# A change to a kernel

A Trainium2 kernel in raw Bass. Each change is traced through the code before it is run; then its result is given, and at the end why.

## The inputs

The reference program's inputs, by name, type and shape:

~~~text
L0_attn_x: float32 [4, 2048, 512]
L0_attn_input_weights: float32 [512, 512]
L0_attn_xis: float32 [512]
L0_attn_proj_matrix: float32 [512, 512]
L0_ffn_router_w: float32 [512, 64]
L0_ffn_gate_w: float32 [64, 512, 256]
L0_ffn_up_w: float32 [64, 512, 256]
L0_ffn_down_w: float32 [64, 256, 512]
L0_ffn_shared_gate_w: float32 [512, 256]
L0_ffn_shared_up_w: float32 [512, 256]
L0_ffn_shared_down_w: float32 [256, 512]
~~~

## The kernel

This version passes the check below. Parts that the changes do not touch are left out, as marked.

~~~python
from contextlib import ExitStack
import concourse.bass as bass
from concourse import mybir
ALU = mybir.AluOpType
ACT = mybir.ActivationFunctionType
F32 = mybir.dt.float32
F32R = mybir.dt.float32r
BF16 = mybir.dt.bfloat16
I32 = mybir.dt.int32
U32 = mybir.dt.uint32
AX_X = mybir.AxisListType.X
P = 128
H = 512
HB = H // P
TOKENS = 8192
GROUP = 512
J = GROUP // P
GROUPS = TOKENS // GROUP
# ... lines 19 to 24 left out
CB = CAP // P
I = 256
IB = I // P
SCALE = 2.5
EPS = 1e-5
RSQRT_SEED = 0x5F3759DF
# ... lines 31 to 36 stand in the diff
BLOCKS = TOKENS // P
CHUNK = 4
CHUNKS = E // CHUNK
E_COLS = [slice(48, 48 + CAP), slice(32, 32 + CAP)]
class Turn:
    def __init__(self, i, b, odd=0):
        self.i, self.b, self.odd = i, b, odd
        self.n = 2 * i + b
        self.q = 2 * odd + b
    def next(self):
        return Turn(self.i, 1, self.odd) if self.b == 0 else Turn(self.i + 1, 0, 1 - self.odd)
    def prev(self):
        return Turn(self.i, 0, self.odd) if self.b == 1 else Turn(self.i - 1, 1, 1 - self.odd)
def turn(n):
    return Turn(n // 2, n % 2, n // 2 % 2)
def four(i, k):
    return Turn(i + k // 2, k % 2, 1 - k // 2)
def at_least(eng, sem, value):
    if not (isinstance(value, int) and value <= 0):
        eng.wait_ge(sem, value)
def build(nc, x, iw, xis, proj, router_w, gate_w, up_w, down_w, sgate_w, sup_w, sdown_w, out):
    with ExitStack() as ctx:
        def sb(name, shape, dt=F32):
            return ctx.enter_context(nc.sbuf_tensor(name, shape, dt))
        def ps(name, shape):
            return ctx.enter_context(nc.psum_tensor(name, shape, F32))
        def sem(name):
            return ctx.enter_context(nc.semaphore(name))
        rows = nc.dram_tensor("rows", [TOKENS + SPARE, ROW], F32).ap()
        counts_d = nc.dram_tensor("counts_d", [E, 1 + BLOCKS, P], BF16).ap()
        proj_hi = sb("proj_hi", [P, HB, H], F32R)
        proj_lo = sb("proj_lo", [P, HB, H], F32R)
        wt_hi = sb("wt_hi", [P, HB, H], F32R)
        wt_lo = sb("wt_lo", [P, HB, H], F32R)
        sgu_hi = sb("sgu_hi", [P, GU], F32R)
        sgu_lo = sb("sgu_lo", [P, GU], F32R)
# ... lines 73 to 77 left out
        feat_hi = sb("feat_hi", [P, HB, GROUP], F32R)
# ... lines 79 to 94 left out
        ab2 = sb("ab2", [P, HB])
        less = sb("less", [P, 2, HB])
        less_r = sb("less_r", [P, 2, HB], F32R)
# ... lines 98 to 104 stand in the diff
        pool_sink2 = sb("pool_sink2", [P, 1])
        pool_sink3 = sb("pool_sink3", [P, 1])
        stats = sb("stats", [P, J, 6])
        mean_var = sb("mean_var", [P, J, 2])
        var_eps = sb("var_eps", [P, J])
        rstd = sb("rstd", [P, J])
        rstd2 = sb("rstd2", [P, J])
        iw_sums = sb("iw_sums", [P, 2, HB])
        iw_sums_r = sb("iw_sums_r", [P, 2, HB], F32R)
        iw_sums3 = sb("iw_sums3", [P, HB, 2, 3])
        iw_row = sb("iw_row", [6, H], F32R)
        feat = sb("feat", [P, 2, GROUP])
        gate_t = sb("gate_t", [P, GROUP])
# ... lines 118 to 121 left out
        outs = [sb(f"outs{b}", [P, 2, H]) for b in range(2)]
# ... lines 123 to 141 left out
        slot_token = sb("slot_token", [P, CHUNK, CB])
        slot_spare = sb("slot_spare", [P, CHUNK, CB])
        raw = [sb(f"raw{b}", [P, GU + DN]) for b in range(2)]
# ... lines 145 to 150 stand in the diff
        square = hid
        iw_raw = raw[1][:, 0:HB * (H + 1)].rearrange("p (c d) -> p c d", c=HB)
        shared_raw = raw[0][:, 0:GU].rearrange("p (m h i) -> p m h i", m=2, h=HB)
# ... lines 154 to 156 left out
        xe = [xbuf[b][:].rearrange("p j h -> p (j h)")[:, 0:CB * ROW].rearrange("p (c h) -> p c h", c=CB)
# ... lines 158 to 160 left out
        egu_raw = [raw[b][:, 0:GU].rearrange("p (a q i) -> p a i q", q=P, i=IB) for b in range(2)]
        edn_hi = [sdn_hi[:, :], feat_hi[:, 0:IB, :].rearrange("p a b -> p (a b)")]
# ... lines 163 to 171 left out
        ptr_e = ptr[:].rearrange("p a b -> p (a b)").rearrange("p (h c) -> p h c", h=HB)
# ... lines 173 to 175 left out
        pads_made = sem("pads_made")
        proj_copied = sem("proj_copied")
# ... lines 178 to 182 left out
        proj_loaded = [sem(f"proj_loaded{half}") for half in range(2)]
        iw_loaded = [sem(f"iw_loaded{half}") for half in range(2)]
        router_loaded = sem("router_loaded")
# ... lines 186 to 193 left out
        shared_loaded = sem("shared_loaded")
# ... lines 195 to 202 left out
        moments_made = sem("moments_made")
        xn_made = sem("xn_made")
        norm_made = sem("norm_made")
# ... lines 206 to 211 stand in the diff
        xt_hi_made = sem("xt_hi_made")
        xt_lo_made = sem("xt_lo_made")
        dot_done = sem("dot_done")
# ... lines 215 to 243 left out
        gu_loaded = [sem(f"gu_loaded{b}") for b in range(2)]
# ... lines 245 to 260 left out
        down_done = sem("down_done")
        e_out_made = sem("e_out_made")
        added = sem("added")
# ... lines 264 to 269 stand in the diff
        counts_groups = counts_d[:, 1:, :].rearrange("e (g q j) t -> g j e q t", q=2, j=2)
        chunks_own = counts_d[:, 1:, :].rearrange("(n c) b t -> n b c t", c=CHUNK)
        chunks_prev = counts_d.rearrange("(n c) b t -> n b c t", c=CHUNK)
        block = ctx.enter_context(nc.Block())
        @block.sync
        def _(sp):
            def load_x(g):
                sp.dma_start(xbuf[g.b][:], x_groups[g.n]).then_inc(x_loaded[g.b], 16)
            def load_x_quads(g):
# ... lines 279 to 294 stand in the diff
                sp.dma_start(raw[b][:, GU:].rearrange("p (c h) -> p c h", c=IB),
# ... lines 296 to 312 stand in the diff
            def store_counts(g):
                sp.wait_ge(counts_made, g.n + 1)
                for j in range(2):
                    sp.dma_start(counts_groups[g.n, j], counts[g.b][j * E:(j + 1) * E]).then_inc(
                        counts_stored[g.b], 16)
            def load_chunk(n):
                at_least(sp, past_made, n)
                sp.dma_start(counts_own[:], chunks_own[n]).then_inc(chunk_loaded, 16)
                sp.dma_start(counts_prev[:], chunks_prev[n]).then_inc(chunk_loaded, 16)
            def load_residual(g):
                for a in range(2):
                    at_least(sp, out_stored[a], 16 * g.n)
                    sp.dma_start(outs[a][:], x_halves[g.n, a]).then_inc(residual_loaded[a], 16)
            def store_out(g, a):
                sp.wait_ge(out_free, 2 + J * g.n + 2 * a + 2)
# ... lines 328 to 344 stand in the diff
                sp.wait_ge(quad_turned, 2 * (GROUPS - 2))
                load_gate_up(1, gate_w[1], up_w[1])
                load_down(1, down_w[1])
                sp.wait_ge(xt_lo_made, 2 * (GROUPS + 2))
                load_gate_up(0, gate_w[0], up_w[0])
                load_down(0, down_w[0])
                store_out(g, 0)
                store_w(nxt)
                store_counts(nxt)
                store_out(g, 1)
# ... lines 355 to 368 stand in the diff
            load_shared_down(0)
            sp.wait_ge(consts_made, 1)
            sp.dma_start(counts_d[:, 0, :], no_count[:]).then_inc(table_made, 16)
            for c in range(SPARE // P):
                at = slice(TOKENS + c * P, TOKENS + (c + 1) * P)
                sp.dma_start(rows[at, :], zeros).then_inc(table_made, 16)
                sp.dma_start(out[at, :], zeros[:, 0:H]).then_inc(table_made, 16)
# ... lines 376 to 385 left out
            group(turn(0), first=True)
            group(turn(1))
            with sp.Fori(1, GROUPS // 2 - 1) as i:
                for b in range(2):
                    group(Turn(i, b))
            before_last_group(turn(GROUPS - 2))
            load_residual(turn(GROUPS - 1))
            for b in range(2):
                sp.wait_ge(counts_stored[b], 32 * GROUPS // 2)
            load_chunk(0)
            load_chunk(1)
            store_out(turn(GROUPS - 1), 0)
# ... lines 398 to 400 left out
            store_out(turn(GROUPS - 1), 1)
# ... lines 402 to 420 left out
        def _(act):
            copy = ACT.Copy
            def features(s, r, hi, scale=None):
                act.wait_ge(dot_done, HB * s + r + 1)
                at_least(act, feat_lo_made, HB * s + r - 1)
                act.activation(feat[:, r % 2], pmm[r % 2], ACT.Exp, scale=ab[:, r:r + 1]).then_inc(exp_done, 1)
                act.wait_ge(exp_done, HB * s + r + 1)
                if scale is None:
                    act.activation(hi[:, r, :], feat[:, r % 2], copy).then_inc(feat_hi_made, 1)
                else:
                    act.activation(hi[:, r, :], feat[:, r % 2], copy, scale=scale).then_inc(feat_hi_made, 1)
            def hidden(g, i):
                act.wait_ge(gate_done, IB * g.n + i + 1)
                at_least(act, hid_made, IB * g.n + i)
                act.activation(gate_t[:], pmm[0], ACT.Tanh, scale=0.5).then_inc(tanh_done, 1)
# ... lines 436 to 438 left out
            def copy_logits(g):
                act.wait_ge(logits_t_done, g.n + 1)
                at_least(act, chosen_made, g.n)
# ... lines 442 to 446 left out
            def hi_half(n, half, dst, psum=ptr):
                act.wait_ge(turned, 2 * n + half + 1)
                act.activation(dst[:, 2 * half:2 * half + 2, :], psum[:], copy).then_inc(xt_hi_made, 1)
            def hi_quad(g, half):
                act.wait_ge(quad_turned, 2 * (g.n - 2) + half + 1)
                act.wait_ge(up_done, IB * (g.n - 1))
                at = slice(2 * half, 2 * half + 2)
# ... lines 454 to 462 left out
                    ins.then_inc(signs_summed, 1)
            def group(g, first=False, last=False):
# ... lines 465 to 476 stand in the diff
                if first:
                    hi_half(nxt.n + 2, 1, xt_hi[nxt.b])
                hidden_hi(g, 0)
                if last:
                    sum_signs(0)
                else:
                    copy_logits(nxt)
                    exp_logits(nxt)
                hidden(g, 1)
                hidden_hi(g, 1)
                if last:
                    sum_signs(1)
# ... lines 489 to 495 stand in the diff
                    act.wait_ge(iw_norm_made, r)
            hi_half(0, 0, proj_hi, ptr)
            hi_half(0, 1, proj_hi, pmm2)
# ... lines 499 to 505 stand in the diff
            act.activation(less_row[:], ppos[0:6, :], copy).then_inc(less_row_made, 1)
            act.wait_ge(iw_sums_turned, 1)
            act.activation(iw_row[:], ppos[0:6, :], copy).then_inc(iw_row_made, 1)
            act.wait_ge(router_less_made, 1)
            act.activation(router[:, :, 0:E], router_raw, copy).then_inc(router_hi_made, 1)
            act.wait_ge(ab2_made, 1)
            features(0, 0, wt_hi, scale=ab2[:, 0:1])
            features(0, 1, wt_hi, scale=ab2[:, 1:2])
            features(0, 2, wt_hi, scale=ab2[:, 2:3])
            for half in range(2):
                hi_half(2, half, xt_hi[0], (pout2, ptr)[half])
            act.wait_ge(shared_less_made, 1)
            act.activation(sgu_hi[:], raw[0][:, 0:GU], copy).then_inc(shared_hi_made, 1)
            features(0, 3, wt_hi, scale=ab2[:, 3:4])
# ... lines 520 to 522 left out
            act.activation(sdn_hi[:], raw[0][:, GU:], copy).then_inc(shared_hi_made, 1)
            group(turn(0), first=True)
            group(turn(1))
            with act.Fori(1, GROUPS // 2 - 1) as i:
                for b in range(2):
                    group(Turn(i, b))
            group(turn(GROUPS - 2))
            group(turn(GROUPS - 1), last=True)
            def gate_up_hi(e):
                act.wait_ge(gu_loaded[e.b], 32 * (e.i + 1))
                act.activation(egu_hi[e.b].rearrange("p (a i q) -> p a i q", i=IB, q=P), egu_raw[e.b],
                               copy).then_inc(egu_hi_made, 1)
            def down_hi(e):
                act.wait_ge(dn_loaded[e.b], 16 * (e.i + (2 if e.b == 0 else 1)))
                act.activation(edn_hi[e.b], raw[e.b][:, GU:], copy).then_inc(edn_hi_made, 1)
            def e_turned_hi(e):
                act.wait_ge(e_turned, e.n + 1)
                act.activation(xt_hi[e.b][:, :, E_COLS[e.b]], ptr_e, copy).then_inc(e_xt_hi_made, 1)
            def e_silu(e):
                act.wait_ge(e_gate_done, e.n + 1)
                at_least(act, e_hid_made, e.n)
                act.activation(gate_t[:], pmm[0], ACT.Silu).then_inc(silu_done, 1)
# ... lines 545 to 569 left out
            act.wait_ge(up_done, IB * GROUPS)
# ... lines 571 to 573 left out
            for b in range(2):
                act.wait_ge(out_stored[b], 16 * GROUPS)
# ... lines 576 to 584 left out
        def _(dve):
            steps = [0]
            def step(ins, base=0, apart=False):
                ins.then_inc(vec_step, 1)
                steps[0] += 1
                dve.wait_ge(vec_step, base + steps[0])
                if apart:
                    dve.memset(wait_carrier[:], 0.0)
            def split(values, rounded, three, lo, made):
# ... lines 594 to 598 left out
                dve.tensor_tensor(at[:, :, :, lo], values[:], rounded[:].bitcast(F32), ALU.subtract).then_inc(made, 1)
            def less_first(dst, source, first):
                return dve.tensor_tensor(dst, source, first, ALU.subtract)
            def lo_half(n, half, hi, lo, psum=ptr):
                dve.wait_ge(xt_hi_made, 2 * n + half + 1)
                at = slice(2 * half, 2 * half + 2)
                dve.tensor_tensor(lo[:, at, :], psum[:], hi[:, at, :].bitcast(F32), ALU.subtract).then_inc(
                    xt_lo_made, 1)
            def turn_quad(g, half):
                dve.wait_ge(quad_loaded, 16 * HB * (g.n - 1))
                at_least(dve, xt_hi_made, 2 * (g.n - 1 + 2) + 2)
                at = slice(2 * half, 2 * half + 2)
                dve.transpose(xt_whole[:, at, :].rearrange("p c (k i) -> p c k i", i=SQ),
                              quad_blocks[:, at]).then_inc(quad_turned, 1)
            def lo_quad(g, half):
                dve.wait_ge(xt_hi_made, 2 * (g.n + 2) + half + 1)
                at = slice(2 * half, 2 * half + 2)
                dve.tensor_tensor(xt_lo[g.b][:, at, :], xt_whole[:, at, :], xt_hi[g.b][:, at, :].bitcast(F32),
                                  ALU.subtract).then_inc(xt_lo_made, 1)
            def features_lo(s, r, hi, lo, scale=1.0):
                dve.wait_ge(feat_hi_made, HB * s + r + 1)
                if isinstance(scale, float):
                    ins = dve.tensor_tensor(lo[:, r, :], feat[:, r % 2], hi[:, r, :].bitcast(F32), ALU.subtract)
                else:
                    ins = dve.scalar_tensor_tensor(out=lo[:, r, :], in0=feat[:, r % 2], scalar=scale,
                                                   in1=hi[:, r, :].bitcast(F32), op0=ALU.mult,
                                                   op1=ALU.subtract)
                ins.then_inc(feat_lo_made, 1)
            def moments(g):
                dve.wait_ge(x_loaded[g.b], 16 + 16 * (P // SQ) * g.i)
                for j in range(J):
                    ins = dve.bn_stats(stats[:, j, :], xbuf[g.b][:, j, :])
                ins.then_inc(moments_made, 1)
            def deviations(g, base):
                dve.wait_ge(moments_made, g.n + 1)
                dve.memset(wait_carrier[:], 0.0)
                for j in range(J):
                    ins = dve.bn_aggr(mean_var[:, j, :], stats[:, j, :])
                step(ins, base)
                step(dve.tensor_scalar(var_eps[:], mean_var[:, :, 1], EPS, None, ALU.add), base)
                step(dve.tensor_scalar(rstd2[:].bitcast(I32), var_eps[:].bitcast(I32), 1, None,
                                       ALU.arith_shift_right), base)
                step(dve.tensor_scalar(rstd[:].bitcast(I32), rstd2[:].bitcast(I32), -1.0,
                                       float(RSQRT_SEED), ALU.mult, ALU.add), base)
                for _ in range(3):
                    step(dve.tensor_tensor(rstd2[:], rstd[:], rstd[:], ALU.mult), base)
                    step(dve.scalar_tensor_tensor(out=rstd2[:], in0=rstd2[:], scalar=-0.5, in1=var_eps[:],
                                                  op0=ALU.mult, op1=ALU.mult), base)
                    step(dve.scalar_tensor_tensor(out=rstd[:], in0=rstd2[:], scalar=1.5, in1=rstd[:],
                                                  op0=ALU.add, op1=ALU.mult), base)
# ... lines 649 to 665 stand in the diff
                step(dve.reciprocal(score[:], expn[:]), base)
            def best_in_group(base):
                step(dve.tensor_reduce(gmax[:], score[:].rearrange("p j (g e) -> p (j g) e", e=EG), AX_X,
                                       ALU.max), base)
            def rank_groups(base):
                other = gmax[:].unsqueeze(2).to_broadcast([P, J, RG, RG])
                own = gmax[:].unsqueeze(3).to_broadcast([P, J, RG, RG])
                dve.tensor_tensor(beats[:, :, :, 0:RG], other, own, ALU.is_gt)
                step(dve.tensor_tensor(beats[:, :, :, RG:], other, own, ALU.is_equal), base)
                step(dve.tensor_tensor(beats[:, :, :, RG:], beats[:, :, :, RG:],
                                       lower[:].unsqueeze(1).to_broadcast([P, J, RG, RG]), ALU.mult), base)
                step(dve.tensor_reduce(rank[:], beats[:].rearrange("p j g o -> p (j g) o"), AX_X, ALU.add), base)
            def choose(g, base):
                step(dve.scalar_tensor_tensor(
                    out=masked[:].rearrange("p j (g e) -> p (j g) e", e=EG),
                    in0=rank[:].unsqueeze(2).to_broadcast([P, J * RG, EG]), scalar=float(TOP_GROUPS),
                    in1=score[:].rearrange("p j (g e) -> p (j g) e", e=EG), op0=ALU.is_lt, op1=ALU.mult), base,
# ... lines 683 to 690 left out
            def weigh(g, base):
                step(dve.tensor_reduce(wsum[:], top[:], AX_X, ALU.add), base)
                step(dve.tensor_scalar(wsum[:], wsum[:], 1e-9, None, ALU.max), base)
                step(dve.reciprocal(wsum[:], wsum[:]), base)
                at_least(dve, w_stored, 16 * g.n)
                step(dve.scalar_tensor_tensor(out=weight[:], in0=taken[:], scalar=0.0, in1=masked[:],
                                              op0=ALU.is_lt, op1=ALU.mult), base)
                dve.scalar_tensor_tensor(out=weight[:], in0=weight[:], scalar=SCALE,
                                         in1=wsum[:].unsqueeze(2).to_broadcast([P, J, E]),
                                         op0=ALU.mult, op1=ALU.mult).then_inc(w_made, 1)
# ... lines 701 to 705 left out
            def pass_blocks(n):
# ... lines 707 to 710 left out
                dve.tensor_tensor(past[:], slot_row[:].unsqueeze(1).to_broadcast([1 + BLOCKS, CHUNK, CAP]),
                                  counts_prev[:, :, P - 1:P].to_broadcast([1 + BLOCKS, CHUNK, CAP]),
                                  ALU.is_ge).then_inc(past_made, 1)
            def slot_tokens(n):
                for q in range(2):
                    dve.wait_ge(signs_summed, 2 * n + q + 1)
                    at = slice(2 * q, 2 * q + 2)
                    dve.scalar_tensor_tensor(out=slot_token[:, at, :], in0=sign_sum[:, at, :], scalar=0.5,
                                             in1=plook[q][:, :, :, P - 1], op0=ALU.mult,
                                             op1=ALU.add).then_inc(token_made, 1)
                dve.wait_ge(token_made, 2 * n + 2)
                dve.scalar_tensor_tensor(out=slot_spare[:], in0=slot_token[:], scalar=float(TOKENS),
                                         in1=slot_id[:], op0=ALU.is_ge, op1=ALU.mult).then_inc(spare_made, 1)
                dve.wait_ge(spare_made, n + 1)
                dve.tensor_tensor(slot_cols[:, bass.ds(CHUNK * CB * n, CHUNK * CB)],
                                  slot_token[:].rearrange("p e c -> p (e c)"),
                                  slot_spare[:].rearrange("p e c -> p (e c)"), ALU.add).then_inc(slot_cols_made, 1)
            def hidden(g, i, base):
                dve.wait_ge(tanh_done, IB * g.n + i + 1)
                step(dve.scalar_tensor_tensor(out=gate_a[:], in0=gate_t[:], scalar=1.0, in1=pmm[0],
                                              op0=ALU.add, op1=ALU.mult), base)
                dve.wait_ge(up_done, IB * g.n + i + 1)
                at_least(dve, hid_hi_made, IB * g.n + i)
                dve.scalar_tensor_tensor(out=hid[:], in0=gate_a[:], scalar=0.5, in1=pmm[1],
                                         op0=ALU.mult, op1=ALU.mult).then_inc(hid_made, 1)
            def hidden_lo(g, i):
                dve.wait_ge(hid_hi_made, IB * g.n + i + 1)
                dve.tensor_tensor(shid_lo[:, i, :], hid[:], shid_hi[:, i, :].bitcast(F32),
                                  ALU.subtract).then_inc(hid_lo_made, 1)
            def output(g, j):
# ... lines 741 to 743 left out
                dve.tensor_tensor(tile, pout[j % 2], tile, ALU.add).then_inc(out_free, 1)
            def group(g, base, before_last=False, last=False):
                nxt = g.next()
# ... lines 747 to 766 stand in the diff
                if not last:
                    scores(nxt, base)
                    best_in_group(base)
                    rank_groups(base)
                hidden(g, 1, base)
                if not last:
                    choose(nxt, base)
                hidden_lo(g, 1)
                if last:
                    slot_tokens(0)
                    pass_blocks(1)
                else:
                    weigh(nxt, base)
                output(g, 0)
                output(g, 1)
                if not last:
                    count(nxt)
                if last:
                    gate_up_lo(turn(0))
                    slot_tokens(1)
                elif not before_last:
# ... lines 788 to 790 left out
                if last:
# ... lines 792 to 794 left out
            def gate_up_lo(e):
                dve.wait_ge(egu_hi_made, e.n + 1)
                dve.tensor_tensor(egu_lo[e.b].rearrange("p (a i q) -> p a i q", i=IB, q=P), egu_raw[e.b],
# ... lines 798 to 818 stand in the diff
                lo_half(0, half, proj_hi, proj_lo, (ptr, pmm2)[half])
# ... lines 820 to 830 stand in the diff
            deviations(turn(0), 0)
            normalise(turn(0), 0)
# ... lines 833 to 839 stand in the diff
            dve.tensor_tensor(router[:, :, E:], router_raw, router[:, :, 0:E].bitcast(F32),
                              ALU.subtract).then_inc(router_made, 1)
            features_lo(0, 2, wt_hi, wt_lo, scale=ab2[:, 2:3])
            for half in range(2):
                lo_half(2, half, xt_hi[0], xt_lo[0], (pout2, ptr)[half])
            features_lo(0, 3, wt_hi, wt_lo, scale=ab2[:, 3:4])
            moments(turn(1))
# ... lines 847 to 849 left out
            def first_group(g, base):
                nxt = g.next()
                features_lo(1, 0, feat_hi, feat_lo)
                normalise(nxt, base)
                features_lo(1, 1, feat_hi, feat_lo)
                best_in_group(base)
                rank_groups(base)
                features_lo(1, 2, feat_hi, feat_lo)
                features_lo(1, 3, feat_hi, feat_lo)
                lo_half(nxt.n + 2, 0, xt_hi[nxt.b], xt_lo[nxt.b])
                choose(g, base)
                weigh(g, base)
                lo_half(nxt.n + 2, 1, xt_hi[nxt.b], xt_lo[nxt.b])
                moments(Turn(g.i + 1, g.b))
# ... lines 864 to 884 left out
            def down_lo(e):
                dve.wait_ge(edn_hi_made, e.n + 1)
                dve.tensor_tensor(edn_lo[e.b], raw[e.b][:, GU:], edn_hi[e.b].bitcast(F32),
                                  ALU.subtract).then_inc(edn_lo_made, 1)
            def slot_weights(e):
                at_least(dve, e_out_made, CB * (e.n - 3))
                dve.tensor_copy(slot_w[e.q][:].unsqueeze(2), xe[e.b][:, :, bass.ds(H + e.n, 1)]).then_inc(
                    slot_w_made, 1)
            def e_turned_lo(e):
                dve.wait_ge(e_xt_hi_made, e.n + 1)
                slot_weights(e)
                dve.tensor_tensor(xt_lo[e.b][:, :, E_COLS[e.b]], ptr_e, xt_hi[e.b][:, :, E_COLS[e.b]].bitcast(F32),
                                  ALU.subtract).then_inc(e_xt_lo_made, 1)
            def e_hidden(e):
# ... lines 899 to 902 left out
                dve.tensor_tensor(hid[:], gate_t[:], pmm[1], ALU.mult).then_inc(e_hid_made, 1)
            def e_hidden_lo(e):
                dve.wait_ge(e_hid_hi_made, e.n + 1)
                dve.tensor_tensor(hid_lo[:, e.b].rearrange("p a b -> p (a b)"), hid[:],
                                  hid_hi[:, e.b].rearrange("p a b -> p (a b)").bitcast(F32),
                                  ALU.subtract).then_inc(e_hid_lo_made, 1)
            def stage(e, next_rows=True, next_weights=True, look=None):
# ... lines 910 to 916 left out
                if look is not None:
                    look[0](look[1])
            e_turned_lo(turn(0))
            output(turn(GROUPS - 1), 3)
# ... lines 921 to 929 left out
        @block.tensor
        def _(pe):
            def products(psum, pairs, first=True, final=True):
                for n, (lh, ll, rh, rl) in enumerate(pairs):
                    pe.matmul(psum, lh, rh, start=first and n == 0, stop=False)
                    pe.matmul(psum, lh, rl, start=False, stop=False)
                    ins = pe.matmul(psum, ll, rh, start=False, stop=final and n == len(pairs) - 1)
                return ins
            def turn_half(n, src, half, psum=ptr, free=None):
# ... lines 939 to 945 stand in the diff
                for c in range(HB):
                    ins = pe.transpose(ppos[0:6, c * P:(c + 1) * P], small[:, c].rearrange("p t k -> p (t k)"),
                                       ident[:])
                return ins
            def projected(r, hi, lo, blocks=range(HB), final=False):
                at = slice(r * P, (r + 1) * P)
                return products(pmm[r % 2], [(proj_hi[:, d, at], proj_lo[:, d, at], hi[:, d, :], lo[:, d, :])
                                             for d in blocks], first=0 in blocks, final=final)
# ... lines 954 to 956 left out
            def dense_dots(g, blocks=range(HB)):
                pe.wait_ge(xt_lo_made, 2 * (g.n + 2) + 2)
                for r in blocks:
                    if r < 2:
                        at_least(pe, hid_made, IB * g.n)
                    pe.wait_ge(exp_done, HB * (g.n + 1) + r - 1)
                    projected(r, xt_hi[g.b], xt_lo[g.b], final=True).then_inc(dot_done, 1)
            def shared_products(g, i, m, blocks=range(HB)):
                if 0 not in blocks:
                    pass
                elif i == 0:
# ... lines 968 to 971 left out
                at = [slice(m * HB * I + h * I + i * P, m * HB * I + h * I + (i + 1) * P) for h in range(HB)]
                ins = products(pmm[m], [(sgu_hi[:, at[h]], sgu_lo[:, at[h]], xt_hi[g.b][:, h, :],
                                         xt_lo[g.b][:, h, :]) for h in blocks],
                               first=0 in blocks, final=final)
# ... lines 976 to 1015 left out
            def shared_down(g, j):
                at = slice(j * P, (j + 1) * P)
                pe.wait_ge(hid_lo_made, IB * (g.n + 1))
                products(pout[j % 2], [(shid_hi[:, i, at], shid_lo[:, i, at], sdn_hi[:, i * H:(i + 1) * H],
                                           sdn_lo[:, i * H:(i + 1) * H]) for i in range(IB)],
                         first=False).then_inc(out_done, 1)
# ... lines 1022 to 1024 left out
            def group(g):
                nxt = g.next()
                first = isinstance(g.n, int) and g.n == 0
                dense_dots(g, range(1 if first else 0, HB))
                if first:
                    pe.wait_ge(xn_made, nxt.n + 1)
                    pe.wait_ge(norm_made, nxt.n + 1)
# ... lines 1032 to 1040 left out
                fold_logits(nxt)
# ... lines 1042 to 1045 left out
                if first:
# ... lines 1047 to 1049 left out
                count(nxt)
                output(g, 2)
                output(g, 3)
            def last_group(g):
# ... lines 1054 to 1056 left out
                pe.wait_ge(expn_made, GROUPS)
# ... lines 1058 to 1070 left out
            pe.wait_ge(proj_copied, 2)
            turn_half(0, xn, 0, free=0)
            turn_half(0, xn, 1, psum=pmm2, free=0)
            pe.wait_ge(less_made, 1)
            turn_six(less3).then_inc(less_turned, 1)
            for half in range(2):
                pe.wait_ge(iw_loaded[half], 16)
            pe.wait_ge(pads_made, 1)
            turn_half(1, iw_raw, 0, psum=pout2, free=0)
            turn_half(1, iw_raw, 1, free=1)
            pe.wait_ge(xt_lo_made, 3)
            projected(0, xt_hi[1], xt_lo[1], (0, 1))
            pe.wait_ge(xt_lo_made, 4)
# ... lines 1084 to 1091 left out
            for r in range(2, HB):
                pe.wait_ge(exp_done, r - 1)
                if r == HB - 1:
                    pe.wait_ge(xn_made, 1)
                    pe.wait_ge(norm_made, 1)
                    turn_half(2, xn, 0, psum=pout2, free=3)
                    turn_half(2, xn, 1, free=4)
# ... lines 1099 to 1107 left out
            with pe.Fori(1, GROUPS // 2 - 1) as i:
                for b in range(2):
                    group(Turn(i, b))
            group(turn(GROUPS - 2))
            last_group(turn(GROUPS - 1))
            def e_turn(e):
                pe.wait_ge(gathered[e.b], 16 * CB * (e.i + 1))
# ... lines 1115 to 1121 stand in the diff
                pe.wait_ge(e_xt_lo_made, e.n + 1)
                pe.wait_ge(egu_lo_made, e.n + 1)
                at_least(pe, e_hid_made, e.n)
                for m in parts:
                    for i in range(IB):
                        at = [slice(m * HB * I + h * I + i * P, m * HB * I + h * I + (i + 1) * P)
# ... lines 1128 to 1132 left out
            def e_down(e):
                pe.wait_ge(e_hid_lo_made, e.n + 1)
                pe.wait_ge(edn_lo_made, e.n + 1)
                for c in range(CB):
                    at_least(pe, e_out_made, CB * (e.n - 1) + c + 1)
                    at = slice(c * P, (c + 1) * P)
                    products(pout[c], [
                        (hid_hi[:, e.b, i, at], hid_lo[:, e.b, i, at], edn_hi[e.b][:, i * H:(i + 1) * H],
                         edn_lo[e.b][:, i * H:(i + 1) * H]) for i in range(IB)]).then_inc(down_done, 1)
            e_turn(turn(0))
            shared_down(turn(GROUPS - 1), 3)
# ... lines 1144 to 1146 left out
            pe.wait_ge(out_free, 2 + J * GROUPS)
# ... lines 1148 to 1166 left out
        def _(pool):
            steps = [0]
            def step(ins):
                ins.then_inc(pool_step, 1)
                steps[0] += 1
# ... lines 1172 to 1207 left out
            pool.tensor_tensor(sgu_lo[:], raw[0][:, 0:GU], sgu_hi[:].bitcast(F32), ALU.subtract).then_inc(
                shared_lo_made, 1)
            pool.wait_ge(shared_hi_made, 2)
            pool.tensor_tensor(sdn_lo[:], raw[0][:, GU:], sdn_hi[:].bitcast(F32), ALU.subtract).then_inc(
                shared_lo_made, 1)
            pool.wait_ge(table_made, 16 * (1 + 2 * SPARE // P))
            last_row = pool.to_reg(TOKENS + SPARE - 1)
            with pool.Fori(0, GROUPS // 2) as i:
                for b in range(2):
                    g = Turn(i, b)
                    pool.wait_ge(chosen_made, g.n + 1)
                    for j in range(J):
                        at_least(pool, earlier_made, J * g.n + j)
                        after = earlier[b][:, j + 1, :] if j < J - 1 else earlier[1 - b][:, 0, :]
                        pool.tensor_tensor(after, earlier[b][:, j, :], chosen[:, j, :], ALU.add).then_inc(
                            earlier_made, 1)
            def gather(e):
                for c in range(CB):
                    at = CB * e.n + c
                    pool.indirect_dma_start(
                        out=xe[e.b][:, c, :], out_offset=None, in_=rows,
                        in_offset=bass.IndirectOffsetOnAxis(ap=slot_cols[:, at:at + 1], axis=0),
                        bounds_check=last_row, oob_is_err=True).then_inc(gathered[e.b], 16)
            def add_rows(e):
                at_least(pool, added, 16 * CB * e.n)
                for c in range(CB):
                    at = CB * e.n + c
                    pool.wait_ge(e_out_made, at + 1)
                    pool.indirect_dma_start(
                        out=out, out_offset=bass.IndirectOffsetOnAxis(ap=slot_cols[:, at:at + 1], axis=0),
# ... lines 1238 to 1244 stand in the diff
                    pool.wait_ge(slot_cols_made, n // CHUNK + 1)
                if n >= 2:
                    pool.wait_ge(slot_w_made, n - 1)
                gather(turn(n))
                if n == 3:
                    for b in range(2):
                        pool.wait_ge(out_stored[b], 16 * GROUPS)
# ... lines 1252 to 1259 left out
def kernel(**inputs):
# ... lines 1261 to 1270 left out
    args.append(nc.dram_tensor("out_0_dram", (TOKENS + SPARE, H), _mybir.dt.from_np(_np.dtype("float32")),
# ... lines 1272 to 1274 left out
    return r.results[0]["out_0_dram"][:TOKENS].reshape(4, 2048, H)
~~~

## The check

Each version is built for the chip and then run in the instruction-level simulator with its race detector on. The run must end, and the outputs must be finite and agree with the reference within bounds. A version can fail by a data race, a semaphore race, a deadlock, NaN or inf, wrong values, a read of memory that it has not written, or a refusal by the build. The simulator fills memory that was never written with NaN and refuses most reads of bytes that still belong to an earlier tile.

## Change 1, to the kernel above

~~~diff
--- before.py
+++ after.py
@@ -31,6 +31,8 @@
 SLOTS = E * CAP
 SPARE = CAP
 SQ = 32
+XN_STD = 64
+XN_QUAD = 16 * (HB + P // SQ)
 ROW = H + E
 GU = 2 * HB * I
 DN = IB * H
@@ -98,7 +100,8 @@
         less3 = sb("less3", [P, HB, 2, 3])
         less_row = sb("less_row", [6, H], F32R)
         xbuf = [sb(f"xbuf{b}", [P, J, H]) for b in range(2)]
-        xn = sb("xn", [P, J, H + 1])
+        xn = sb("xn", [P, J, H])
+        xn_first = sb("xn_first", [P, J])
         wait_carrier = sb("wait_carrier", [P, 1])
         pool_carrier = sb("pool_carrier", [P, 1])
         pool_sink = sb("pool_sink", [P, 1])
@@ -145,6 +148,7 @@
         slot_cols = sb("slot_cols", [P, E * CB], U32)
         slot_w = [sb(f"slot_w{q}", [P, CB]) for q in range(4)]
         router_raw = gate_a[:, 0:HB * E].rearrange("p (c e) -> p c e", c=HB)
+        xn_quarters = xn[:].rearrange("p j h -> p (j h)").rearrange("p (b j c) -> p b j c", b=HB, j=J)
         quad = raw[1][:, 0:J * H]
         quad_blocks = quad.rearrange("p (k i c) -> p c k i", i=SQ, c=HB)
         xt_whole = raw[0][:, 0:HB * GROUP].rearrange("p (c t) -> p c t", c=HB)
@@ -206,6 +210,7 @@
         xn_stored = sem("xn_stored")
         quad_loaded = sem("quad_loaded")
         quad_turned = sem("quad_turned")
+        first_kept = sem("first_kept")
         w_made = sem("w_made")
         w_stored = sem("w_stored")
         turned = sem("turned")
@@ -264,6 +269,7 @@
         x_groups = x.rearrange("b s h -> (b s) h").rearrange("(g j p) h -> g p j h", j=J, p=P)
         x_halves = x.rearrange("b s h -> (b s) h").rearrange("(g a j p) h -> g a p j h", a=2, j=2, p=P)
         x_quads = x.rearrange("b s h -> (b s) h").rearrange("(g q j t) h -> g q t j h", q=P // SQ, j=J, t=SQ)
+        rows_squares = rows[0:TOKENS, :].rearrange("(g k t) h -> g t k h", k=J * P // SQ, t=SQ)
         rows_quads = rows[0:TOKENS, :].rearrange("(g q j t) h -> g q t j h", q=P // SQ, j=J, t=SQ)
         rows_groups = rows[0:TOKENS, :].rearrange("(g j p) h -> g p j h", j=J, p=P)
         out_halves = out[0:TOKENS, :].rearrange("(g a j p) h -> g a p j h", a=2, j=2, p=P)
@@ -279,16 +285,12 @@
                 for q in range(P // SQ):
                     sp.dma_start(xbuf[g.b][q:P:P // SQ], x_quads[g.n, q]).then_inc(x_loaded[g.b], 16)
             def load_gate_up(b, gate, up):
-                sp.dma_start(raw[b][:, 0:GU // 2], gate.rearrange("(p c) i -> p (c i)", p=P)).then_inc(
-                    gu_loaded[b], 16)
-                sp.dma_start(raw[b][:, GU // 2:GU], up.rearrange("(p c) i -> p (c i)", p=P)).then_inc(
-                    gu_loaded[b], 16)
-            def load_shifted(place, source, loaded):
-                full = (P - 1) * HB
-                sp.dma_start(place[0:P - 1], source[1:1 + full].rearrange("(p c) n -> p c n", c=HB)).then_inc(loaded, 16)
-                sp.dma_start(place[P - 1:P, 0:HB - 1], source[1 + full:].rearrange("(p c) n -> p c n", p=1)).then_inc(
-                    loaded, 16)
-                sp.dma_start(place[P - 1:P, HB - 1], source[0:1]).then_inc(loaded, 16)
+                sp.dma_start(raw[b][:, 0:GU // 2].rearrange("p (c i) -> p c i", c=HB),
+                             gate.rearrange("(c p) i -> p c i", p=P)).then_inc(gu_loaded[b], 16)
+                sp.dma_start(raw[b][:, GU // 2:GU].rearrange("p (c i) -> p c i", c=HB),
+                             up.rearrange("(c p) i -> p c i", p=P)).then_inc(gu_loaded[b], 16)
+            def load_rows(place, source, loaded):
+                sp.dma_start(place, source.rearrange("(p c) n -> p c n", p=P)).then_inc(loaded, 16)
             def load_down(b, down):
                 sp.dma_start(raw[b][:, GU:], down.rearrange("(p c) h -> p (c h)", p=P)).then_inc(dn_loaded[b], 16)
             def load_shared_down(b):
@@ -296,17 +298,27 @@
                              sdown_w.rearrange("(c p) h -> p c h", p=P)).then_inc(dn_loaded[b], 16)
             def store_xn(g):
                 sp.wait_ge(xn_made, g.n + 1)
-                sp.dma_start(rows_groups[g.n][:, :, 0:H], xn[:, :, 0:H]).then_inc(xn_stored, 16)
+                sp.dma_start(rows_groups[g.n][:, :, 1:H], xn[:, :, 1:]).then_inc(xn_stored, 16)
+                sp.wait_ge(first_kept, g.n + 1)
+                sp.dma_start(rows_groups[g.n][:, :, 0:1], xn_first[:].unsqueeze(2),
+                             allow_slow_non_contiguous=True).then_inc(xn_stored, 16)
             def load_quad(g):
                 sp.wait_ge(xn_made, g.n + 1)
                 sp.wait_ge(norm_made, g.n + 1)
                 at_least(sp, quad_turned, 2 * (g.n - 2))
+                sp.wait_ge(xn_stored, XN_STD + XN_QUAD * (g.n - 2))
                 for b in range(HB):
-                    sp.dma_start(quad[b * SQ:(b + 1) * SQ, :], xn[:, :, 1 + b * P:1 + (b + 1) * P]).then_inc(
-                        quad_loaded, 16)
+                    sp.dma_start(quad[b * SQ:(b + 1) * SQ, :], xn_quarters[:, b]).then_inc(quad_loaded, 16)
             def store_xn_quads(g):
+                sp.wait_ge(quad_loaded, 16 * HB * (g.n - 1))
+                for b in range(HB):
+                    at = slice(1 if b == 0 else 0, P)
+                    sp.dma_start(rows_squares[g.n][:, :, b * P + at.start:(b + 1) * P],
+                                 quad[b * SQ:(b + 1) * SQ, :].rearrange("p (k c) -> p k c", c=P)[:, :, at]).then_inc(
+                        xn_stored, 16)
                 for q in range(P // SQ):
-                    sp.dma_start(rows_quads[g.n, q][:, :, 0:H], xn[q:P:P // SQ, :, 0:H]).then_inc(xn_stored, 16)
+                    sp.dma_start(rows_quads[g.n, q][:, :, 0:1], xn_first[q:P:P // SQ].unsqueeze(2),
+                                 allow_slow_non_contiguous=True).then_inc(xn_stored, 16)
             def store_w(g):
                 sp.wait_ge(w_made, g.n + 1)
                 sp.dma_start(rows_groups[g.n][:, :, H:ROW], weight[:]).then_inc(w_stored, 16)
@@ -328,17 +340,17 @@
                 sp.dma_start(out_halves[g.n, a], outs[a][:]).then_inc(out_stored[a], 16)
             def group(g, first=False):
                 nxt, later = g.next(), Turn(g.i + 1, g.b)
-                load_residual(g)
                 if first:
                     store_xn(nxt)
                 else:
                     load_x_quads(later)
+                load_residual(g)
                 store_out(g, 0)
                 store_w(nxt)
                 store_counts(nxt)
                 load_quad(later)
+                store_out(g, 1)
                 store_xn_quads(later)
-                store_out(g, 1)
             def before_last_group(g):
                 nxt = g.next()
                 load_residual(g)
@@ -355,14 +367,16 @@
             sp.dma_start(xis_row[:], xis.rearrange("(c p) -> c p", p=P)).then_inc(xis_loaded, 16)
             for source, place, loaded in ((proj, xbuf[1], proj_loaded), (iw, iw_raw, iw_loaded)):
                 for half in range(2):
-                    at = slice(half * (H // 2 + 1), (H // 2 + 1, H)[half])
+                    at = slice(1 if half == 0 and source is iw else half * H // 2, (half + 1) * H // 2)
                     sp.dma_start(place[:, :, at], source.rearrange("(c p) d -> p c d", p=P)[:, :, at]).then_inc(
                         loaded[half], 16)
+            sp.dma_start(iw_raw[:, :, H:], iw.rearrange("(c p) d -> p c d", p=P)[:, :, 0:1],
+                         allow_slow_non_contiguous=True).then_inc(iw_loaded[1], 16)
             load_x(turn(0))
-            load_shifted(router_raw, router_w, router_loaded)
+            load_rows(router_raw, router_w, router_loaded)
             sp.dma_start(router_first, router_w[0:1, :].to_broadcast([P, E])).then_inc(router_loaded, 16)
-            load_shifted(shared_raw[:, 0], sgate_w, shared_loaded)
-            load_shifted(shared_raw[:, 1], sup_w, shared_loaded)
+            load_rows(shared_raw[:, 0], sgate_w, shared_loaded)
+            load_rows(shared_raw[:, 1], sup_w, shared_loaded)
             for m, source in enumerate((sgate_w, sup_w)):
                 sp.dma_start(shared_first[:, m], source[0:1, :].to_broadcast([P, I])).then_inc(
                     shared_loaded, 16)
@@ -465,12 +479,12 @@
                 nxt = g.next()
                 features(1 + g.n, 0, feat_hi)
                 features(1 + g.n, 1, feat_hi)
+                features(1 + g.n, 2, feat_hi)
                 if not first and not last:
                     hi_quad(nxt, 0)
-                features(1 + g.n, 2, feat_hi)
+                features(1 + g.n, 3, feat_hi)
                 if not first and not last:
                     hi_quad(nxt, 1)
-                features(1 + g.n, 3, feat_hi)
                 if first:
                     hi_half(nxt.n + 2, 0, xt_hi[nxt.b])
                 hidden(g, 0)
@@ -489,7 +503,7 @@
             act.wait_ge(ab_made, 1)
             act.activation(ab2[:], ab[:], ACT.Exp, scale=2.0).then_inc(ab2_exp, 1)
             def square_sum(r):
-                ins = act.activation(square[:] if r % 2 == 0 else gate_t[:], iw_raw[:, r, 0:H], ACT.Square,
+                ins = act.activation(square[:] if r % 2 == 0 else gate_t[:], iw_raw[:, r, 1:], ACT.Square,
                                      accum_out=iw_sums[:, 0, r:r + 1])
                 if r >= 1:
                     ins.then_inc(iw_norm_made, 1)
@@ -499,7 +513,7 @@
             for half in range(2):
                 hi_half(1, half, xt_hi[1], (pout2, ptr)[half])
             for half in range(2):
-                act.wait_ge(iw_loaded[half], 16)
+                act.wait_ge(iw_loaded[half], 16 * (half + 1))
             for r in range(HB):
                 square_sum(r)
             act.wait_ge(less_turned, 1)
@@ -649,17 +663,26 @@
             def normalise(g, base):
                 if isinstance(g.n, int) and g.n <= 2:
                     dve.wait_ge(turned, 2 * (g.n + 2))
-                    at_least(dve, xn_stored, 16 * g.n)
+                    at_least(dve, xn_stored, 32 * g.n)
                 else:
                     dve.wait_ge(quad_loaded, 16 * HB * (g.n - 2))
-                    dve.wait_ge(xn_stored, 32 + 16 * (P // SQ) * (g.n - 2))
+                    dve.wait_ge(xn_stored, XN_STD + XN_QUAD * (g.n - 2))
+                std = isinstance(g.n, int) and g.n < 2
+                first = xn[:, :, 0] if std else xn_quarters[:, 0, :, 0]
                 for j in range(J):
-                    ins = dve.tensor_scalar(xn[:, j, 0:H], xbuf[g.b][:, j, :], mean_var[:, j, 0:1],
-                                            rstd[:, j:j + 1], ALU.subtract, ALU.mult)
+                    if std:
+                        ins = dve.tensor_scalar(xn[:, j], xbuf[g.b][:, j, :], mean_var[:, j, 0:1], rstd[:, j:j + 1],
+                                                ALU.subtract, ALU.mult)
+                    else:
+                        ins = dve.tensor_scalar(xn_quarters[:, :, j], xbuf[g.b][:, j, :].rearrange(
+                            "p (b c) -> p b c", b=HB), mean_var[:, j, 0:1], rstd[:, j:j + 1], ALU.subtract, ALU.mult)
                 ins.then_inc(xn_made, 1)
                 step(dve.tensor_tensor(rstd2[:], rstd[:], rstd[:], ALU.mult), base)
-                dve.scalar_tensor_tensor(out=xn[:, :, H], in0=mean_var[:, :, 1], scalar=float(H),
-                                         in1=rstd2[:], op0=ALU.mult, op1=ALU.mult).then_inc(norm_made, 1)
+                dve.wait_ge(xn_made, g.n + 1)
+                dve.tensor_copy(xn_first[:], first).then_inc(first_kept, 1)
+                dve.wait_ge(first_kept, g.n + 1)
+                dve.scalar_tensor_tensor(out=first, in0=mean_var[:, :, 1], scalar=float(H), in1=rstd2[:],
+                                         op0=ALU.mult, op1=ALU.mult).then_inc(norm_made, 1)
             def scores(g, base):
                 dve.wait_ge(expn_made, g.n + 1)
                 step(dve.tensor_scalar(expn[:], expn[:], 1.0, None, ALU.add), base)
@@ -747,20 +770,21 @@
                 features_lo(1 + g.n, 0, feat_hi, feat_lo)
                 if not last:
                     turn_quad(nxt, 0)
-                    turn_quad(nxt, 1)
                 features_lo(1 + g.n, 1, feat_hi, feat_lo)
                 if not last:
-                    lo_quad(nxt, 0)
+                    turn_quad(nxt, 1)
                 features_lo(1 + g.n, 2, feat_hi, feat_lo)
                 if not last:
-                    lo_quad(nxt, 1)
+                    lo_quad(nxt, 0)
                 features_lo(1 + g.n, 3, feat_hi, feat_lo)
                 if last:
                     pass_blocks(0)
-                elif not before_last:
-                    moments(Turn(g.i + 1, g.b))
+                else:
+                    lo_quad(nxt, 1)
                 hidden(g, 0, base)
                 hidden_lo(g, 0)
+                if not last and not before_last:
+                    moments(Turn(g.i + 1, g.b))
                 outputs(g, base, before_last, last)
             def outputs(g, base, before_last=False, last=False):
                 nxt, later = g.next(), Turn(g.i + 1, g.b)
@@ -798,21 +822,21 @@
                                   egu_hi[e.b].bitcast(F32).rearrange("p (a i q) -> p a i q", i=IB, q=P),
                                   ALU.subtract).then_inc(egu_lo_made, 1)
             dve.memset(wait_carrier[:], 0.0).then_inc(out_free, 2)
-            dve.memset(iw_raw[:, :, H], 0.0).then_inc(pads_made, 1)
+            dve.memset(iw_raw[:, :, 0], 0.0).then_inc(pads_made, 1)
             dve.wait_ge(xis_turned, 1)
             dve.tensor_copy(ab[:], ppos[:, 0:HB]).then_inc(ab_made, 1)
             dve.wait_ge(ab_made, 1)
             step(dve.tensor_scalar(less[:, 0], ab[:], -0.5, None, ALU.mult))
-            dve.tensor_copy(xn[:, :, H], less[:, 0])
+            dve.tensor_copy(xn[:, :, 0], less[:, 0])
             dve.wait_ge(ab2_exp, 1)
             dve.tensor_scalar(ab2[:], ab2[:], 1.0 / H, None, ALU.mult).then_inc(ab2_made, 1)
             dve.wait_ge(proj_loaded[0], 16)
             dve.tensor_copy(less[:, 1], xbuf[1][:, :, 0])
-            less_first(xn[:, :, 1:H // 2 + 1], xbuf[1][:, :, 1:H // 2 + 1],
+            less_first(xn[:, :, 1:H // 2], xbuf[1][:, :, 1:H // 2],
+                       xbuf[1][:, :, 0:1].to_broadcast([P, HB, H // 2 - 1])).then_inc(proj_copied, 1)
+            dve.wait_ge(proj_loaded[1], 16)
+            less_first(xn[:, :, H // 2:], xbuf[1][:, :, H // 2:],
                        xbuf[1][:, :, 0:1].to_broadcast([P, HB, H // 2])).then_inc(proj_copied, 1)
-            dve.wait_ge(proj_loaded[1], 16)
-            less_first(xn[:, :, H // 2 + 1:H], xbuf[1][:, :, H // 2 + 1:H],
-                       xbuf[1][:, :, 0:1].to_broadcast([P, HB, H // 2 - 1])).then_inc(proj_copied, 1)
             dve.wait_ge(proj_copied, 2)
             split(less, less_r, less3, 1, less_made)
             for half in range(2):
@@ -820,11 +844,11 @@
             for half in range(2):
                 lo_half(1, half, xt_hi[1], xt_lo[1], (pout2, ptr)[half])
             for half in range(2):
-                dve.wait_ge(iw_loaded[half], 16)
-            step(dve.tensor_reduce(iw_sums[:, 1], iw_raw[:, :, 0:H], AX_X, ALU.add))
+                dve.wait_ge(iw_loaded[half], 16 * (half + 1))
+            step(dve.tensor_reduce(iw_sums[:, 1], iw_raw[:, :, 1:], AX_X, ALU.add))
             dve.wait_ge(iw_norm_made, HB - 1)
             split(iw_sums, iw_sums_r, iw_sums3, 2, iw_sums_made)
-            dve.wait_ge(router_loaded, 64)
+            dve.wait_ge(router_loaded, 32)
             less_first(router_raw, router_raw, router_first.unsqueeze(1).to_broadcast([P, HB, E])).then_inc(
                 router_less_made, 1)
             moments(turn(0))
@@ -833,7 +857,7 @@
             dve.wait_ge(ab2_made, 1)
             features_lo(0, 0, wt_hi, wt_lo, scale=ab2[:, 0:1])
             features_lo(0, 1, wt_hi, wt_lo, scale=ab2[:, 1:2])
-            dve.wait_ge(shared_loaded, 128)
+            dve.wait_ge(shared_loaded, 64)
             less_first(shared_raw, shared_raw, shared_first.unsqueeze(2).to_broadcast([P, 2, HB, I])).then_inc(
                 shared_less_made, 1)
             dve.wait_ge(router_hi_made, 1)
@@ -939,7 +963,7 @@
                 at_least(pe, xt_lo_made, 2 * n + half if free is None else free)
                 for h in range(2):
                     for j in range(J):
-                        block = src[:, j, 1 + 2 * half + h::HB]
+                        block = src[:, j, 2 * half + h:H:HB]
                         ins = pe.transpose(psum[:, h, j * P:(j + 1) * P], block, ident[:])
                 ins.then_inc(turned, 1)
             def turn_six(small):
@@ -1115,7 +1139,7 @@
                 at_least(pe, e_xt_lo_made, e.n)
                 for h in range(HB):
                     for c in range(CB):
-                        ins = pe.transpose(ptr_e[:, h, c * P:(c + 1) * P], xe[e.b][:, c, h:H:HB],
+                        ins = pe.transpose(ptr_e[:, h, c * P:(c + 1) * P], xe[e.b][:, c, h * P:(h + 1) * P],
                                            ident[:])
                 ins.then_inc(e_turned, 1)
             def e_gate_up(e, parts=(0, 1)):
@@ -1238,7 +1262,7 @@
                         in_=outs[e.b][:, c, :], in_offset=None, bounds_check=last_row,
                         oob_is_err=True, compute_op=ALU.add).then_inc(added, 16)
             pool.wait_ge(slot_cols_made, 1)
-            pool.wait_ge(xn_stored, 32 + 16 * (P // SQ) * (GROUPS - 2))
+            pool.wait_ge(xn_stored, XN_STD + XN_QUAD * (GROUPS - 2))
             pool.wait_ge(w_stored, 16 * GROUPS)
             for n in range(E):
                 if n % CHUNK == 0 and n > 0:
~~~

### Trace

1. The hunks in order.
 - Constants `XN_STD = 64` and `XN_QUAD = 16 * (HB + P // SQ)`.
 - `xn` shrinks to `[P, J, H]`; new `xn_first`, view `xn_quarters`, semaphore `first_kept`, DRAM view `rows_squares`.
 - Weight loads: `load_gate_up` goes to `(c p)`, `load_rows` replaces `load_shifted`.
 - `store_xn`, `load_quad` and `store_xn_quads` are rewritten; the last now reads `quad`, which is `raw[1][:, 0:2048]`.
 - SP `group` moves `load_residual`, `store_out(g, 1)` and `store_xn_quads`.
 - Start loads: the column split of `proj` and `iw`, plus a third `iw` DMA into `iw_raw[:, :, H:]` on `iw_loaded[1]`.
 - ACT: feature/`hi_quad` order, the `square_sum` range, the `iw_loaded` waits.
 - DVE: `normalise`, group order, start section, waits 32 and 64.
 - PE: `turn_half` and `e_turn` slices.
 - Pool: the `xn_stored` total.

2. `xn_stored` totals. `store_xn` posts two DMAs, 32 a group, so groups 0 and 1 give 64 = `XN_STD`. `store_xn_quads` posts 4 + 4 DMAs, 128 = `XN_QUAD`. `normalise` waits 32 for group 1, 64 for group 2, 64+128 = 192 for group 3, and 64+128·13 = 1728 for group 15. Each is the full total of the preceding groups, and no later store is issued before that normalise. Pool waits 64+128·14 = 1856, the final total. The counts agree.

3. Is `xn_first` written before it is read? DVE waits `xn_made`, copies into `xn_first`, waits `first_kept`, and only then overwrites `first`. `store_xn` waits `first_kept`. `store_xn_quads` follows `load_quad`, which waited `norm_made`, and that increment comes after `first_kept`. Its next overwrite follows the `xn_stored` wait in `normalise`. `store_xn` also reads `xn[:, :, 1:]` while DVE writes column 0, and those columns are disjoint. Closed.

4. Layout. `x_quads` puts token (q, j, t) on partition 4t+q. The load of `xn_quarters[:, b]`, 128 × 512 elements, into 32 × 2048 gives partition b·32+t and column (q, j, c), so k = 4q+j. `rows_squares` has row g·512 + k·32 + t, which matches. Column 0 is skipped for b=0 and supplied from `xn_first`. `quad_blocks` splits c into i·4+c', giving feature 4·partition+c', which equals `load_rows` with `(p c)` and `turn_half` with `2 * half + h:H:HB`. For the experts, `h * P:(h + 1) * P` agrees with `(c p)`. The values agree.

5. The norm feature is now feature 0. `less_first` makes router row 0 zero. For `iw_raw`, column 0 is zeroed by DVE, the DMAs bring columns 1..511, and the third brings original column 0 to column 512. Sums over `1:` cover 512 elements. In `proj`, `xn[:, :, 1:256]` uses width 255 and `256:` uses width 256, so the shapes agree.

6. Does the new ACT/DVE order deadlock? ACT runs features 0, 1, 2, `hi_quad` 0, feature 3, `hi_quad` 1. DVE runs lo 0, `turn_quad` 0, lo 1, `turn_quad` 1, lo 2, `lo_quad` 0, lo 3, `lo_quad` 1. Feature 2 needs lo 0 and feature 3 needs lo 1. `hi_quad` 0 needs `turn_quad` 0, and `lo_quad` 0 needs `hi_quad` 0. No cycle. In the first SP group, `store_xn(turn(1))` waits for `normalise(turn(1))`, which sits before any output needs a residual. That closes too.

7. Who waits on `iw_loaded[1]`? Its increments are now 16 from the DMA of columns 256..511 and 16 from `sp.dma_start(iw_raw[:, :, H:], ...).then_inc(iw_loaded[1], 16)`. SP issues them with no wait between. ACT and DVE were moved to `16 * (half + 1)`, that is 32. PE still has
 `for half in range(2): pe.wait_ge(iw_loaded[half], 16)`,
 followed by `turn_half(1, iw_raw, 0, psum=pout2, free=0)`, which reads columns 0, 4, ... up to 508 of every block j.

8. Can 16 be met without the second half having landed? The Trainium skill's DMA page says a DMA's 16 comes as separate increments from up to 16 engines, that completion is not FIFO per issuing engine, and that two DMAs in flight on one semaphore can satisfy a wait before the first has landed. Here 10 increments from the half load and 6 from the one-column load make 16. Is there another order for PE? Its earlier waits are `ident_made` 1, `xis_loaded` 16, `proj_copied` 2, `less_made` and `pads_made` 1; the DVE chain up to `less_made` waits on `proj_loaded`, never on `iw_loaded`. The DVE wait of 32 comes later and PE does not see it before the transposes. Nothing closes this: the wait can be met by different increments, at startup, on the first pass.

9. Overwriting `quad`. `load_quad` gained `sp.wait_ge(xn_stored, XN_STD + XN_QUAD * (g.n - 2))`, which guards the stores reading `raw[1]`. Group 15's stores are issued in SP group 13. Then `before_last_group` has `load_residual(g)`, `sp.wait_ge(quad_turned, 2 * (GROUPS - 2))` and `load_gate_up(1, ...)`, which writes `raw[1][:, 0:2048]`. `quad_turned` = 28 follows `quad_loaded` and says nothing about `xn_stored` reaching 1856. The residual's `out_stored` wait does not cover it either. So a store's read of `quad` and a load's write are unordered, a data race late in the run.

10. Remaining places. `router_loaded` is 2 DMAs = 32. `shared_loaded` is 2+2 = 64. `store_out(g, 1)` before `store_xn_quads(later)` delays `xn_stored`, which the next group's normalise needs after its own outputs start. Both totals are sound. The new DVE operands stay in SBUF on the same partitions.

11. Weighing. Two orderings are missing: PE's wait of 16 on a semaphore with two outstanding 16s, and the reuse of `raw[1]` in `before_last_group`. The first is met in the opening phase of PE's stream, long before group 14. The forecast is a semaphore race at `iw_loaded[1]`, with the data race on `raw[1]` as the runner-up.

Verdict before the run: it fails with a semaphore race (chance of passing: 6 in 100).

### Result

The version failed with a semaphore race.

~~~text
SemaphoreRace: PE (I-2729) waits for semaphore $113 iw_loaded1 >= 16, which can be met by SP (I-56) (incremented it to 16) and also by SP (I-57) (incremented it to 32): on hardware the wait may pass after either.
~~~

## Trying a fix

Steps 7 and 8 found it: I-2729 is PE's wait of 16 on `iw_loaded1`, semaphore $113; I-56 is the half load and I-57 the one-column load. PE must wait for 32, as ACT and DVE do. Step 9's missing `xn_stored` wait is mended too.

~~~diff
--- before.py
+++ after.py
@@ -356,4 +356,5 @@
                 load_residual(g)
                 sp.wait_ge(quad_turned, 2 * (GROUPS - 2))
+                sp.wait_ge(xn_stored, XN_STD + XN_QUAD * (GROUPS - 2))
                 load_gate_up(1, gate_w[1], up_w[1])
                 load_down(1, down_w[1])
@@ -1099,5 +1100,5 @@
             turn_six(less3).then_inc(less_turned, 1)
             for half in range(2):
-                pe.wait_ge(iw_loaded[half], 16)
+                pe.wait_ge(iw_loaded[half], 16 * (half + 1))
             pe.wait_ge(pads_made, 1)
             turn_half(1, iw_raw, 0, psum=pout2, free=0)
~~~

PE now waits for 16 and 32, the full totals of the two semaphores. In `before_last_group` the wait is 64 + 128 * 14 = 1856, every store's increment; all those stores are issued earlier on SP, so it cannot deadlock and no later increment can meet it. It orders their reads of `quad` before the load into `raw[1]`. The remaining risk is a fault in the reordered groups that the early stop hid. Chance of passing: 83 in 100.

The patched version passed the check.

The run confirms that the patched version passes and shows no hidden fault in the reordered groups; it was not run on a chip. The patch cures the fault. It gives up an overlap: PE's transposes of `iw_raw` also wait for column 512, which they do not read. A separate semaphore for that one-column DMA would avoid it. No run tested the `xn_stored` hunk alone, so its need is not proven by a run.

## Why change 1 failed

The rule comes from the message and from the Trainium skill's DMA page: two DMAs in flight on one semaphore can fill a count before the first has fully landed, so only the full total shows that both have. Before the change, one DMA of 16 posted to `iw_loaded[1]`, and PE's wait of 16 was the full total. By that page a chip could be harmed too: PE could transpose columns 256 to 511 before they land (not run).

The trace in hindsight. The forecast was right. Steps 7 and 8 decided it, and they hold. Step 7 names only columns 0, 4, ... 508; the same call with `h` = 1 also reads 1, 5, ... 509. Recounted: 64 + 128·14 = 1856, and `quad_turned` 2·14 = 28.

The results settle the doubt about `iw_loaded[1]`. They do not settle step 9's second fault: the first run stopped without reporting it, and the patched version already had the `xn_stored` wait before `load_gate_up(1, ...)`. That fault rests on the printed lines, where `quad_turned` does not order the stores' reads of `quad`.

Step 10's remark on where the next `normalise` sits rested on left-out lines.

To carry over. When a change adds a DMA to a semaphore that already counts another one in flight, list every engine that waits on that semaphore and check that each wait was raised to the new full total, or give the new DMA its own semaphore.
